# A change to a kernel

A Trainium2 kernel in Tile. Each change is traced through the code before it is run; then its result is given, and at the end why.

## The inputs

From the reference program:

~~~python
kernel_name = 'mk_flamingo_gated_d2_seqx_r4_b9a48d'
~~~

The reference program's inputs, by name, type and shape:

~~~text
x: float32 [16, 112, 256]
ctx_1024: float32 [16, 375, 256]
g_xattn: float32 [2]
g_ffn: float32 [2]
L0_xattn_Wq: float32 [16, 256, 16]
L0_xattn_bq: float32 [16, 16]
L0_xattn_Wk: float32 [16, 256, 16]
L0_xattn_bk: float32 [16, 16]
L0_xattn_Wv: float32 [16, 256, 16]
L0_xattn_bv: float32 [16, 16]
L0_xattn_Wo: float32 [256, 256]
L0_xattn_bo: float32 [256]
L0_ffn_router_w: float32 [256, 14]
L0_ffn_rms_w: float32 [14, 256]
L0_ffn_w1: float32 [14, 256, 512]
L0_ffn_w2: float32 [14, 512, 256]
L0_ffn_rms_w_s: float32 [2, 256]
L0_ffn_w1_s: float32 [2, 256, 512]
L0_ffn_w2_s: float32 [2, 512, 256]
L1_xattn_Wq: float32 [256, 256]
L1_xattn_bq: float32 [256]
L1_xattn_Wk: float32 [256, 256]
L1_xattn_bk: float32 [256]
L1_xattn_Wv: float32 [256, 256]
L1_xattn_bv: float32 [256]
L1_xattn_Wo: float32 [256, 256]
L1_xattn_bo: float32 [256]
L1_ffn_router_w: float32 [4, 256]
L1_ffn_rn_g: float32 [256]
L1_ffn_rn_b: float32 [256]
L1_ffn_w1: float32 [4, 256, 512]
L1_ffn_ln_g: float32 [4, 512]
L1_ffn_ln_b: float32 [4, 512]
L1_ffn_w2: float32 [4, 512, 256]
L1_ffn_on_g: float32 [256]
L1_ffn_on_b: float32 [256]
~~~

## The kernel

This version passes the check below. Parts that the changes do not touch are left out, as marked.

~~~python
from contextlib import ExitStack
import concourse.bass as bass
import concourse.tile as tile
from concourse import mybir
from concourse.masks import make_identity
from concourse._compat import with_exitstack
F32 = mybir.dt.float32
I32 = mybir.dt.int32
AF = mybir.ActivationFunctionType
ALU = mybir.AluOpType
AX = mybir.AxisListType
PSUM = bass.MemoryType.PSUM
P = 128
B, TQ, S, D = 16, 112, 375, 256
KD = D // P
N = B * TQ
NT = N // P
# ... lines 18 to 28 left out
ND = 4
NR = NT - ND
R0 = ND // 2
TILES1 = 2 * NR + E1 - 1
# ... lines 33 to 48 left out
def tile_flamingo(
    ctx: ExitStack, tc: tile.TileContext,
    x, ctxT, ctxN, wq0, wk0, wv0, wo0, wq1, wk1, wv1, wo1, cols, rows,
    router0, router1, wr, wr1, w1s, w2s, out,
):
    nc = tc.nc
    const = ctx.enter_context(tc.tile_pool(name="const", bufs=1))
    keep = ctx.enter_context(tc.tile_pool(name="keep", bufs=1))
# ... lines 57 to 84 left out
    nc.sync.dma_start(out=rows_sb[:, :NROWS], in_=rows.to_broadcast([P, NROWS]))
# ... lines 86 to 97 left out
    written.enter_context(tc.manual_schedule())
    ident = const.tile([P, P], F32, tag="ident", name="ident")
    make_identity(nc, ident)
    bits_i = const.tile([P, 2], I32, tag="bits_i", name="bits_i")
    nc.gpsimd.iota(bits_i, pattern=[[0, 2]], base=0, channel_multiplier=1)
    nc.vector.tensor_scalar(bits_i[:, 1:2], bits_i[:, 0:1], HP - 1, None, ALU.bitwise_and)
    nc.vector.tensor_scalar(bits_i[:, 0:1], bits_i[:, 0:1], HD, None, ALU.bitwise_and)
    spots = const.tile([P, 4], F32, tag="spots", name="spots")
    nc.vector.tensor_copy(spots[:, 1:2], bits_i[:, 1:2])
    nc.vector.tensor_scalar(spots[:, 0:1], spots[:, 1:2], float(HD), None, ALU.is_equal)
    nc.vector.tensor_scalar(spots[:, 1:2], spots[:, 1:2], 0.0, None, ALU.is_equal)
    nc.vector.tensor_scalar(spots[:, 2:4], spots[:, 0:2], -1.0, 1.0, ALU.mult, ALU.add)
    halves = const.tile([P, 2], F32, tag="halves", name="halves")
    nc.vector.tensor_copy(halves[:, 1:2], bits_i[:, 0:1])
    nc.vector.tensor_scalar(halves[:, 1:2], halves[:, 1:2], HD**-1.5, None, ALU.mult)
    nc.vector.tensor_scalar(halves[:, 0:1], halves[:, 1:2], -1.0, HD**-0.5, ALU.mult, ALU.add)
    eps = const.tile([P, 1], F32, tag="eps", name="eps")
    nc.vector.memset(eps, EPS)
    roots = const.tile([P, 2], F32, tag="roots", name="roots")
    nc.gpsimd.memset(roots[:, 0:1], -0.5)
    nc.gpsimd.memset(roots[:, 1:2], 0.5)
    revi = const.tile([P, ER], F32, tag="revi", name="revi")
    ones = const.tile([P, P], F32, tag="ones", name="ones")
    below = const.tile([P, P], F32, tag="below", name="below")
    marks_i = const.tile([P, 48], I32, tag="marks_i", name="marks_i")
    marks = const.tile([P, 48], F32, tag="marks", name="marks")
    below_e = const.tile([P, 2, ER, ER], F32, tag="below_e", name="below_e")
    euler = const.tile([P, 1], F32, tag="euler", name="euler")
    lanes_i = const.tile([P, P], I32, tag="lanes_i", name="lanes_i")
    lanes = const.tile([P, P], F32, tag="lanes", name="lanes")
    tokens_i = const.tile([P, NT], I32, tag="tokens_i", name="tokens_i")
    tokens = const.tile([P, NT], F32, tag="tokens", name="tokens")
    def tables():
        for e in range(ER):
            nc.gpsimd.memset(revi[:, e : e + 1], float(ER - e))
        yield
        nc.gpsimd.memset(ones, 1.0)
        nc.gpsimd.affine_select(
            out=below, in_=ones, pattern=[[1, P]], compare_op=ALU.is_gt, fill=0.0, base=0,
            channel_multiplier=-1,
        )
        nc.gpsimd.iota(marks_i, pattern=[[1, 48]], base=0, channel_multiplier=0)
        nc.vector.tensor_copy(marks, marks_i)
        yield
        for h, (value, op) in enumerate(((float(P), ALU.is_gt), (1.0, ALU.is_ge))):
            nc.gpsimd.memset(below_e[:, h, :, :], value)
            nc.gpsimd.affine_select(
                out=below_e[:, h, :, :], in_=below_e[:, h, :, :], pattern=[[1, ER], [-1, ER]],
                compare_op=op, fill=0.0, base=0, channel_multiplier=0,
            )
        nc.gpsimd.memset(euler, 2.718281828459045)
        yield
        nc.gpsimd.iota(lanes_i, pattern=[[1, P]], base=0, channel_multiplier=0)
        nc.vector.tensor_copy(lanes, lanes_i)
        nc.gpsimd.iota(tokens_i, pattern=[[P, NT]], base=0, channel_multiplier=1)
        nc.vector.tensor_copy(tokens, tokens_i)
        yield
    dram = ctx.enter_context(tc.tile_pool(name="dram", bufs=1, space=bass.MemoryType.DRAM))
# ... lines 156 to 162 stand in the diff
        nc.scalar.activation(tg, rows_sb[:, 4 * D : 4 * D + 4], AF.Tanh)
    def gated(j):
        g = (0, 1, 3, 3)[j]
        nc.vector.tensor_scalar(
            rowsg[:, j, :], rows_sb[:, j * D : (j + 1) * D], tg[:, g : g + 1], None, ALU.mult
        )
    def stats_of(mv, i, src):
        st = work.tile([P, 6], F32, tag="bnst", name="bnst")
        nc.vector.bn_stats(st, src)
        nc.vector.bn_aggr(mv[:, i, :], st)
    def small(name, w=NT):
        return work.tile([P, w], F32, tag=name, name=name, bufs=2)
    def power(out, src, add, to):
        nc.gpsimd.tensor_scalar(out, src, add, None, ALU.add)
        shape = list(out.shape)
        nc.gpsimd.tensor_tensor(
            out, out, roots[:, int(to > 0)].unsqueeze(1).to_broadcast(shape), ALU.pow
        )
    def transposed(pool, tag, mv, scale):
        xT = keep.tile([P, KD, N], F32, tag="xT", name="xT")
        for i in range(0, NT, 2):
            pt = pool.tile([P, KD, 2, P], F32, tag=tag, name="ptx")
            for j in range(2):
                xn = work.tile([P, D], F32, tag="xn1", name="xn", bufs=2)
                nc.vector.tensor_scalar(
                    xn, x_sb[:, i + j, :], mv[:, i + j, 0:1], scale[:, i + j : i + j + 1],
                    ALU.subtract, ALU.mult,
                )
                for k in range(KD):
                    nc.tensor.transpose(pt[:, k, j, :], xn[:, k * P : (k + 1) * P], ident)
            nc.scalar.copy(
                xT[:, :, i * P : (i + 2) * P], pt.rearrange("p k j t -> p k (j t)")
            )
        return xT
    def at_once(parts):
        while True:
            try:
                next(parts)
            except StopIteration as end:
                return end.value
    def two_largest(wk, lg, e, nt):
        sh = [P, nt, e]
        def full(name, shape=sh):
            return wk.tile(shape, F32, tag=f"{name}{e}_{nt}", name=name, bufs=1)
        ohs, tmp, left = full("ohs", [P, nt, 2, e]), full("tmp"), full("left")
        rev = revi[:, ER - e : ER].unsqueeze(1).to_broadcast(sh)
        tops = []
        for r in range(2):
            top, first = full(f"top{r}", [P, nt]), full(f"first{r}", [P, nt])
            tops.append(top)
            nc.vector.tensor_reduce(top, lg, AX.X, ALU.max)
            nc.vector.tensor_tensor(tmp, lg, bc(top, sh), ALU.is_equal)
            nc.vector.tensor_tensor(tmp, tmp, rev, ALU.mult)
            nc.vector.tensor_reduce(first, tmp, AX.X, ALU.max)
            nc.vector.tensor_tensor(ohs[:, :, r, :], tmp, bc(first, sh), ALU.is_equal)
            if r == 0:
                nc.vector.scalar_tensor_tensor(left, ohs[:, :, 0, :], -3e38, lg, ALU.mult, ALU.add)
                lg = left
                yield
        return ohs, tops
    def gates_of(wk, lg, tops, e, nt, tiny, scale, powers=False):
        sh = [P, nt, e]
        n = nt * e
        both = wk.tile([P, n + nt], F32, tag=f"g{e}_{nt}", name="g", bufs=1)
        total = wk.tile([P, nt], F32, tag=f"gs{e}_{nt}", name="gs", bufs=1)
# ... lines 228 to 230 left out
        if powers:
            yield
            nc.gpsimd.tensor_tensor(both, euler.to_broadcast([P, n + nt]), both, ALU.pow)
        else:
            nc.scalar.activation(both, both, AF.Exp)
        yield
        nc.vector.tensor_reduce(total, g, AX.X, ALU.add)
        nc.vector.scalar_tensor_tensor(total, total, tiny, second, ALU.mult, ALU.add)
        nc.vector.tensor_scalar(total, total, 1.0, None, ALU.add)
# ... lines 240 to 242 left out
        gates = keep.tile([P, nt, 2], F32, tag=f"gates{e}_{nt}", name="gates")
# ... lines 244 to 246 left out
    added = {}
    def zeroed(wk, e, nt):
        for name, n in (("both", nt + 3), ("line0", nt + 9), ("line1", nt + 9)):
            t = wk.tile([P, n, e], F32, tag=f"{name}{e}", name=name, bufs=1)
            nc.gpsimd.memset(t, 0.0)
            added.setdefault(e, []).append(t)
    def places(wk, pool, tag, ohs, e, n, nt=NT):
        def full(name, shape, dtype=F32):
            return wk.tile(shape, dtype, tag=f"{name}{e}", name=name, bufs=1)
        both, *lines = added[e]
        nc.vector.tensor_add(both[:, 2 : nt + 2, :], ohs[:, :, 0, :], ohs[:, :, 1, :])
        w = nt + 1
# ... lines 259 to 262 left out
        yield
        before = pool.tile([P, nt + 1, e], F32, tag=tag, name="before")
        nc.tensor.matmul(before, below, both[:, 2 : 2 + w, :], start=True, stop=False)
        nc.tensor.matmul(before, ones, lines[1][:, 8 : 8 + w, :], start=False, stop=True)
        yield
        own_i = full("own_i", [P, e], I32)
        nc.vector.tensor_scalar(own_i, before[:, nt, :], float(P - 1), None, ALU.add)
        nc.vector.tensor_scalar(own_i, own_i, 7, None, ALU.arith_shift_right)
        own = full("own", [P, e])
        nc.vector.tensor_copy(own, own_i)
        sh = [P, 2, e, e]
        up = full("up", sh)
# ... lines 275 to 277 left out
        ends = full("ends", [P, 2, e])
        nc.vector.tensor_reduce(ends, up, AX.X, ALU.add)
        past = full("past", [P, n, e])
# ... lines 281 to 283 left out
        owner = full("owner", [P, n])
        nc.vector.tensor_reduce(owner, past, AX.X, ALU.add)
        owner_i = keep.tile([P, n], I32, tag=f"owner_i{e}", name="owner_i")
        nc.vector.tensor_scalar(owner_i, owner, float(e - 1), None, ALU.min)
        total_i = keep.tile([P, 1], I32, tag=f"total_i{e}", name="total_i")
        nc.vector.tensor_copy(total_i, ends[:, 1, e - 1 : e])
        yield owner_i, total_i
        spot = full("spot", [P, nt, e])
        nc.vector.tensor_tensor(
            spot, before[:, :nt, :], ends[:, 0:1, :].to_broadcast([P, nt, e]), ALU.add
        )
        sh = [P, nt, 2, e]
        nc.vector.tensor_tensor(ohs, ohs, spot.unsqueeze(2).to_broadcast(sh), ALU.mult)
        at = full("at", [P, nt, 2])
        nc.vector.tensor_reduce(at, ohs, AX.X, ALU.add)
        at_i = keep.tile([P, nt, 2], I32, tag=f"at_i{e}", name="at_i")
        nc.vector.tensor_copy(at_i, at)
        return at_i
    def takers(wk, pool, tag, at_i, e, n, nt=NT, gates=None, room=None):
        def full(name, shape, dtype=F32):
            return wk.tile(shape, dtype, tag=f"{name}{e}", name=name, bufs=1)
        parts = []
        for name, op, by in (("lane", ALU.bitwise_and, P - 1), ("tile", ALU.arith_shift_right, 7)):
            t_i = full(f"{name}_i", [P, nt, 2], I32)
            nc.vector.tensor_scalar(t_i, at_i, by, None, op)
            t = full(name, [P, nt, 2])
            nc.vector.tensor_copy(t, t_i)
            parts.append(t)
        lane, tile_ = parts
        yield
        kinds = 1 if gates is None else 2
        if room is None:
            number = full("number", [P, nt, 2, kinds * n])
            heres = [full(f"here{j}", [P, 4, 2, P]) for j in range(2)]
        else:
            room = room()
            size = nt * 2 * kinds * n
            number = room[:, :size].rearrange("p (i r t) -> p i r t", i=nt, r=2)
            heres = [
                room[:, size + j * 8 * P : size + (j + 1) * 8 * P].rearrange(
                    "p (i r t) -> p i r t", i=4, r=2
                )
                for j in range(2)
            ]
        own = number[:, :, :, :n]
        sh = [P, nt, 2, n]
        nc.vector.tensor_tensor(
            own, marks[:, :n].unsqueeze(1).unsqueeze(1).to_broadcast(sh), bc(tile_, sh), ALU.is_equal
        )
        if gates is not None:
            nc.gpsimd.tensor_tensor(number[:, :, :, n:], own, bc(gates, sh), ALU.mult)
        yield
        nc.vector.tensor_tensor(
            own, own, tokens[:, :nt].unsqueeze(2).unsqueeze(3).to_broadcast(sh), ALU.mult
        )
        yield
        pn = pool.tile([P, kinds * n], F32, tag=tag, name="pn")
        def matched(i):
            w = min(4, nt - i)
            here = heres[i // 4 % 2][:, :w]
            sh = [P, w, 2, P]
            nc.vector.tensor_tensor(
                here, lanes.unsqueeze(1).unsqueeze(1).to_broadcast(sh),
                bc(lane[:, i : i + w, :], sh), ALU.is_equal,
            )
            return here
        def summed(i, here):
            for j in range(min(4, nt - i)):
                for r in range(2):
                    nc.tensor.matmul(
                        pn, here[:, j, r, :], number[:, i + j, r, :],
                        start=(i + j == 0 and r == 0), stop=(i + j == nt - 1 and r == 1),
                    )
        here = matched(0)
        for i in range(0, nt, 4):
            yield
            after = matched(i + 4) if i + 4 < nt else None
            summed(i, here)
            here = after
        yield
        taker = keep.tile([P, n], I32, tag=f"taker{e}", name="taker")
        nc.vector.tensor_copy(taker, pn[:, :n])
        if gates is None:
# ... lines 367 to 373 stand in the diff
        for i in range(NT):
            nc.gpsimd.tensor_add(x_sb[:, i, :], x_sb[:, i, :], rowsg[:, j, :])
    def out_proj(pool, tag, i, oT, wo_sb, g, mv):
        po = pool.tile([P, D], F32, tag=tag, name="po")
        for k in range(KD):
            nc.tensor.matmul(
                po, oT[:, k, i * P : (i + 1) * P], wo_sb[:, k, :],
                start=(k == 0), stop=(k == KD - 1),
            )
        nc.vector.scalar_tensor_tensor(
            x_sb[:, i, :], po, tg[:, g : g + 1], x_sb[:, i, :], ALU.mult, ALU.add
        )
        stats_of(mv, i, x_sb[:, i, :])
    blocks = [(t, min(4, NT - t)) for t in range(0, NT, 4)]
    mv0, mv1 = mv_tile("mv0"), mv_tile("mv1")
    def by_token(name):
        return keep.tile([P, NT], F32, tag=name, name=name)
    rstd0, rstd1, ms1, rt1, sc1 = (by_token(n) for n in ("rstd0", "rstd1", "ms1", "rt1", "sc1"))
    lg0 = keep.tile([P, NT, ER], F32, tag="lg0", name="lg0")
    def shared_weights(e):
        w = wpool.tile([P, WR1], F32, tag="w", name="w_sb")
        a = w[:, : KD * HID].rearrange("p (k h) -> p k h", k=KD)
        nc.sync.dma_start(out=a, in_=w1s[e].rearrange("(k p) h -> p k h", p=P))
        c = w[:, KD * HID : KD * HID + KH * D].rearrange("p (k d) -> p k d", k=KH)
        nc.sync.dma_start(out=c, in_=w2s[e].rearrange("(k p) d -> p k d", p=P))
        for k in range(KD):
            nc.gpsimd.tensor_scalar(a[:, k, :], a[:, k, :], col("rms", e * KD + k), None, ALU.mult)
        both.append((a, c))
    both = []
    def hidden_rows():
        return dense.tile([P, KH, 4 * P], F32, tag="hT", name="hT")
    def hidden_piece(new_bank, hT, e, t0, n, m):
        a = both[e][0]
        ph = new_bank()[:, : n * P]
        for k in range(KD):
            nc.tensor.matmul(
                ph, a[:, k, m * P : (m + 1) * P], xT[:, k, t0 * P : (t0 + n) * P],
                start=(k == 0), stop=(k == KD - 1),
            )
        nc.scalar.activation(hT[:, m, : n * P], ph, AF.Silu)
    def output_piece(new_bank, hT, e, t0, j):
        c, i = both[e][1], t0 + j
        py = new_bank()[:, :D]
        for m in range(KH):
            nc.tensor.matmul(
                py, hT[:, m, j * P : (j + 1) * P], c[:, m, :],
                start=(m == 0), stop=(m == KH - 1),
            )
        nc.vector.scalar_tensor_tensor(
            x_sb[:, i, :], py, tg[:, 2:3], x_sb[:, i, :], ALU.mult, ALU.add
        )
    pre = ctx.enter_context(tc.tile_pool(name="pre", bufs=1))
    wqk, wvo = wq0_sb, wk1_sb
    few = pre.tile([P, 2 * KD + 1 + E1], F32, tag="few", name="few")
    bqk, wqb, bb, rbias = few[:, :KD], few[:, KD : 2 * KD], few[:, 2 * KD : 2 * KD + 1], few[:, 2 * KD + 1 :]
    def product(bank, t, left, right, c):
        pw = bank()[:, :D]
        for k in range(KD):
# ... lines 432 to 447 left out
            spreads["at"] = work.tile([P, KD, D], F32, tag="xnp", name="spread", bufs=2)
# ... lines 449 to 461 left out
    def value_bias(bank):
        nc.vector.scalar_tensor_tensor(
            rowsg[:, 1, :], spread_out(bank, "bv1", lambda k: wo1_sb[:, k, :], D), tg[:, 1:2],
            rowsg[:, 1, :], ALU.mult, ALU.add,
# ... lines 466 to 472 left out
    with tc.tile_pool(name="a0", bufs=2) as a0, tc.tile_pool(
        name="a0_s", bufs=1, space=PSUM
    ) as ps_s, tc.tile_pool(name="a0_t", bufs=1, space=PSUM) as ps_t:
# ... lines 476 to 483 left out
        G = 4
# ... lines 485 to 551 left out
        def turned(i):
            pt = bank().rearrange("p (k j t) -> p k j t", k=KD, j=2)
            xn = xns.pop(i)
# ... lines 555 to 560 left out
        def scores(n):
# ... lines 562 to 564 left out
            t0 = (b % G) * TQ
            sps = [pair(h) for h in range(2)]
            for j in range(4):
                r = j * HP
                nc.tensor.matmul(
                    sps[j // 2][:TQ, j % 2, :S],
                    qt[r : r + HP, c, t0 : t0 + TQ], kt[r : r + HP, g, u, :],
# ... lines 572 to 579 left out
        def maxima(n):
            b, c = quads[n]
            t0 = (b % G) * TQ
# ... lines 583 to 585 left out
            nc.vector.tensor_tensor(qms[n], pm, qts[b // G][:, c, t0 : t0 + TQ], ALU.add)
        def turned_scores(n):
            b, c = quads[n]
            kt, qm = kts[b], qms.pop(n)
# ... lines 590 to 628 left out
        def second_turn(b):
            pt = bank()[:, : KD * TQ].rearrange("p (k t) -> p k t", k=KD)
            of = outs.pop(b)
            for k in range(KD):
                nc.tensor.transpose(pt[:, k, :], of[:, k * P : (k + 1) * P], ident[:TQ, :TQ])
            for k in range(KD):
                nc.vector.tensor_scalar(
                    oT[:, k, b * TQ : (b + 1) * TQ], pt[:, k, :], col("bv0", k), None, ALU.add
                )
        def project(i):
# ... lines 639 to 644 left out
            nc.vector.scalar_tensor_tensor(
                x_sb[:, i, :], po, tg[:, 0:1], x_sb[:, i, :], ALU.mult, ALU.add
            )
        def measured1(i):
            stats_of(mv1, i, x_sb[:, i, :])
            one = slice(i, i + 1)
            power(rstd1[:, one], mv1[:, i, 1:2], EPS, -0.5)
            nc.gpsimd.tensor_mul(ms1[:, one], rstd1[:, one], rstd1[:, one])
            nc.gpsimd.tensor_mul(ms1[:, one], ms1[:, one], mv1[:, i, 1:2])
            power(sc1[:, one], ms1[:, one], RMS_EPS, -0.5)
            nc.gpsimd.tensor_mul(sc1[:, one], sc1[:, one], rstd1[:, one])
            power(rt1[:, one], ms1[:, one], RMS_EPS, 0.5)
        def normed1(i):
            xns[i] = work.tile([P, D], F32, tag="xn1", name="xn1", bufs=2)
            nc.vector.tensor_scalar(
                xns[i], x_sb[:, i, :], mv1[:, i, 0:1], sc1[:, i : i + 1], ALU.subtract, ALU.mult
            )
            nc.sync.dma_start(out=xn_rows[i * P : (i + 1) * P, :], in_=xns[i])
        def turned1(i):
            xn = xns.pop(i)
            pt = bank()[:, :D].rearrange("p (k t) -> p k t", k=KD)
            for k in range(KD):
                nc.tensor.transpose(pt[:, k, :], xn[:, k * P : (k + 1) * P], ident)
            nc.scalar.copy(xT[:, :, i * P : (i + 1) * P], pt)
        def logits(i):
            pr = bank()[:, :ER]
            for k in range(KD):
                nc.tensor.matmul(
                    pr, xT[:, k, i * P : (i + 1) * P], router0_sb[:, k, :],
                    start=(k == 0), stop=(k == KD - 1),
                )
            nc.scalar.activation(lg0[:, i, :], pr, AF.Identity, scale=rt1[:, i : i + 1])
        quads = [(b, c) for b in range(B) for c in range(NQ)]
        last = len(quads)
        side = {}
        def at(step, where, f, *args):
            side.setdefault((step, where), []).append((f, args))
        hT = hidden_rows()
        pieces = [(hidden_piece, (bank, hT, 0, *blocks[0], m)) for m in range(KH)]
        pieces += [(output_piece, (bank, hT, 0, blocks[0][0], j)) for j in range(blocks[0][1])]
        for n, (f, args) in enumerate(pieces):
            at(last + 1 + n, 2, f, *args)
        for n, where, f, *args in (
            (1, 0, product, bank, wqk, wq1_sb, wk1_sb, 0),
            (2, 0, product, bank, wqk, wq1_sb, wk1_sb, 1),
            (2, 3, spread, "bk1", 0),
            (2, 3, spread, "bv1", 1),
            (3, 3, spread, "rn_b", 0),
            (3, 0, column, bank, bqk, wk1_sb, "bq1", 0),
            (4, 0, column, bank, bqk, wk1_sb, "bq1", 1),
            (5, 0, column, bank, wqb, wq1_sb, "bk1", 0),
            (5, 0, product, bank, wvo, wv1_sb, wo1_sb, 0),
            (6, 0, column, bank, wqb, wq1_sb, "bk1", 1),
            (6, 0, product, bank, wvo, wv1_sb, wo1_sb, 1),
            (7, 0, value_bias, bank),
            (8, 0, query_bias, bank),
            (8, 0, router_bias, bank),
        ):
            at(last + n, where, f, *args)
        def blank():
            z = work.tile([P, D], F32, tag="xn1", name="zero", bufs=2)
# ... lines 706 to 711 stand in the diff
        at(1, 1, gate_tanh)
        at(9, 3, blank)
        for j in range(4):
            at(2 + j // 2, 3, gated, j)
        at(8, 3, shared_weights, 0)
        at(10, 3, shared_weights, 1)
        for i in (0, 2):
            at(4 + i // 2, 3, biased, i)
        for i, n in ((4, 2), (6, 6), (8, 14), (10, 18), (12, 22)):
            at(n, 3, measured, i)
            at(n + 2, 3, normed0, i)
            at(n + 3, 1, turned, i)
            at(n + 3, 3, biased, i)
        at(0, 1, queries, 0, 1)
        at(0, 2, values, 0, 0)
        for b in range(B):
            n0 = b * NQ
            if b + 2 < B:
                at(n0, 0, context, b + 2)
            at(n0, 0, keys, b, 1)
            at(n0, 2, values, b, 1)
            at(n0 + 1, 0, values, b, 2)
            if b + 1 < B:
                at(n0 + 2, 0, keys, b + 1, 0)
                at(n0 + 3, 2, values, b + 1, 0)
            if b % G >= G - 2 and b + 2 < B:
                at(n0 + 3, 0, queries, (b // G + 1) * G, b % G - (G - 2))
            at(n0 + NQ + 2, 2, first_turn, b)
            at(n0 + NQ + 3, 1, second_turn, b)
        for i in range(NT):
            b = ((i + 1) * P - 1) // TQ + 1
            n = (b + 1) * NQ + 1 if b < B else b * NQ + 3
            at(n, 2, project, i)
            at(n, 3, measured1, i)
            at(n + 2, 3, normed1, i)
            at(n + 3, 1, turned1, i)
            at(n + 4, 1, logits, i)
        warm = single(1)
        def warmed(n):
            nc.tensor.matmul(
                warm[:, : n * P], ident, ident.unsqueeze(1).to_broadcast([P, n, P]),
                start=True, stop=True,
            )
        for _ in range(3):
            warmed(4)
        for t in mzs:
            nc.gpsimd.memset(t, 0.0)
        for t in vas:
            nc.gpsimd.memset(t, 0.0)
            nc.gpsimd.memset(t[:, :, :, HD : HD + 1], 1.0)
        for i in (0, 2):
            for j in range(2):
                stats_of(mv0, i + j, x_sb[:, i + j, :])
            nc.scalar.activation(
                rstd0[:, i : i + 2], mv0[:, i : i + 2, 1], AF.Sqrt, bias=eps
            )
            nc.vector.reciprocal(rstd0[:, i : i + 2], rstd0[:, i : i + 2])
        nc.vector.tensor_scalar(bqs, col("bq0", 0, NQ), HD**-0.5, None, ALU.mult)
        for u in range(2):
            nc.vector.tensor_scalar(
                bks[:, :, u], col("bk0", 0, KD), spots[:, 2 + u : 3 + u], spots[:, u : u + 1],
                ALU.mult, ALU.add,
# ... lines 774 to 778 left out
        place.update(at=1)
# ... lines 780 to 782 left out
        place.update(at=0)
# ... lines 784 to 789 left out
        for n in range(max(side)[0] + 1):
# ... lines 791 to 794 left out
            if n - 2 in pTs:
                apply(n - 2, pTs.pop(n - 2))
# ... lines 797 to 805 left out
    def routed(first, end, wp, sb, ps_h, ps_y, ps_x):
        def routed_in(t):
# ... lines 808 to 811 left out
            nc.sync.dma_start(out=w, in_=wr[bass.ds(e, 1)].rearrange("o p w -> p (o w)"))
            g = sb.tile([P, D], F32, tag="xg", name="xg_sb", bufs=4)
            nc.gpsimd.indirect_dma_start(
                out=g, out_offset=None, in_=xn_rows,
                in_offset=bass.IndirectOffsetOnAxis(ap=taker[:, t : t + 1], axis=0),
# ... lines 817 to 856 left out
    with tc.tile_pool(name="f0", bufs=3) as f0, tc.tile_pool(
        name="f0_h", bufs=3, space=PSUM
    ) as ps_h, tc.tile_pool(name="f0_y", bufs=3, space=PSUM) as ps_y, tc.tile_pool(
        name="f0_x", bufs=2, space=PSUM
    ) as ps_x:
# ... lines 862 to 867 left out
        def run(units, after=lambda n: None):
            prev = None
            for n, (e, t0, w) in enumerate([*units, (None, None, None)]):
                if e is not None:
                    hT = hidden_rows()
                    for m in range(KH):
                        hidden_piece(h_bank, hT, e, t0, w, m)
# ... lines 875 to 879 left out
                prev = (hT, e, t0, w)
        units = [(e, t0, w) for t0, w in blocks for e in range(ES)]
        first, rest = [units[2], units[1], units[3]], units[4:]
        found = {}
        def route(n):
# ... lines 885 to 890 left out
            if n == 1:
                found["taker"] = at_once(
                    takers(f0, ps_x, "x", found["at"], ER, TILES0)
                )
        run(first, route)
        at_i, owner_i, taker, total_i = (found[name] for name in ("at", "owner", "taker", "total"))
# ... lines 897 to 899 left out
    with tc.If(total > OFTEN0):
        with tc.tile_pool(name="g0w", bufs=2) as g0w, tc.tile_pool(name="g0", bufs=2) as g0, tc.tile_pool(
            name="g0_h", bufs=2, space=PSUM
        ) as g0_h, tc.tile_pool(name="g0_y", bufs=2, space=PSUM) as g0_y, tc.tile_pool(
# ... lines 904 to 910 left out
    with tc.tile_pool(name="a1", bufs=2) as a1, tc.tile_pool(
        name="a1_mm", bufs=3, space=PSUM
    ) as ps_mm, tc.tile_pool(name="a1_s", bufs=2, space=PSUM) as ps_s, tc.tile_pool(
        name="a1_t", bufs=1, space=PSUM
    ) as ps_t, tc.tile_pool(name="a1_o", bufs=2, space=PSUM) as ps_o:
# ... lines 916 to 924 left out
        ys = {}
        def fetch(i):
            for r in range(2):
                y = a1.tile([P, D], F32, tag="yb", name="yb", bufs=8)
                nc.gpsimd.indirect_dma_start(
                    out=y, out_offset=None, in_=yg,
                    in_offset=bass.IndirectOffsetOnAxis(ap=at_i[:, i, r : r + 1], axis=0),
                )
                ys[i, r] = y
        def combine(i):
            for r in range(2):
                nc.vector.scalar_tensor_tensor(
                    x_sb[:, i, :], ys.pop((i, r)), gates[:, i, r : r + 1], x_sb[:, i, :],
                    ALU.mult, ALU.add,
# ... lines 939 to 941 left out
            nc.vector.tensor_scalar(one, mv2[:, i, 1:2], EPS, None, ALU.add)
# ... lines 943 to 950 left out
        def turned2(i):
            pt = ps_s.tile([P, KD, P], F32, tag="s", name="ptx")
            xn = xns.pop(i)
# ... lines 954 to 960 left out
        def hidden(u):
            hTs[u] = hidden_rows()
            for m in range(KH):
                yield hidden_piece, (h_bank, hTs[u], *rest[u], m)
        def output(u):
            for j in range(rest[u][2]):
                yield output_piece, (y_bank, hTs[u], *rest[u][:2], j)
# ... lines 968 to 988 left out
        G = 4
# ... lines 990 to 1002 left out
        def scores1(b):
            ps = ps_s.tile([TQ, 512], F32, tag="s", name="ps1")
            t0 = (b % G) * TQ
# ... lines 1006 to 1010 left out
            for c in range(KD):
                nc.tensor.matmul(
                    ps[:, :S], qts[b // G][:, c, t0 : t0 + TQ], ctxs[b][:, c, :],
# ... lines 1014 to 1016 left out
            nc.vector.tensor_scalar(
                qb, ps[:, S : S + 1], bb[:TQ], D**-0.5, ALU.add, ALU.mult
# ... lines 1019 to 1022 left out
            nc.vector.scalar_tensor_tensor(top, mx, D**-0.5, qb, ALU.mult, ALU.add)
# ... lines 1024 to 1052 left out
        def project1(i):
# ... lines 1054 to 1061 left out
            nc.vector.scalar_tensor_tensor(
                x_sb[:, i, :], po, tg[:, 1:2], x_sb[:, i, :], ALU.mult, ALU.add
# ... lines 1064 to 1068 left out
        zeroed(f1, E1, NR)
# ... lines 1070 to 1072 left out
        dense_tiles = [*range(R0), *range(R0 + NR, NT)]
# ... lines 1074 to 1083 left out
        def normed3(i):
# ... lines 1085 to 1089 left out
            if i not in own_x:
                r = i - R0
                nc.sync.dma_start(out=xn1_rows[r * P : (r + 1) * P, :], in_=xns[i])
            nc.gpsimd.tensor_add(x_sb[:, i, :], x_sb[:, i, :], rowsg[:, 3, :])
        def turned3(i):
            pt = ps_mm.tile([P, KD, P], F32, tag="mm", name="ptr")
            xn = xns.pop(i)
# ... lines 1097 to 1103 left out
        def logits3(i):
# ... lines 1105 to 1109 left out
            nc.vector.scalar_tensor_tensor(
                lg1[:, i, :], pr, inv3[:, i : i + 1], rbias, ALU.mult, ALU.add
            )
        late = {}
        def at(step, where, f, *args):
            late.setdefault((step, where), []).append((f, args))
# ... lines 1116 to 1127 left out
        units = [(e, i) for e in range(E1) for i in dense_tiles[:R0]]
        ahead = len(units)
        units += [(None, t) for t in range(TILES1)]
        units += [(e, i) for i in dense_tiles[R0:] for e in range(E1)]
# ... lines 1132 to 1134 left out
        loads = [key_of(units[0]), key_of(units[R0])]
        sorted_ = {}
        def weights_in(key):
# ... lines 1138 to 1140 left out
            if kind == "t":
                e = nc.values_load(
                    sorted_["owner"][0:1, e : e + 1], engines=[mybir.EngineType.SP],
                    min_val=0, max_val=E1 - 1,
                )
                nc.sync.dma_start(out=w, in_=wr1[bass.ds(e, 1)].rearrange("o p w -> p (o w)"))
# ... lines 1147 to 1154 left out
        def rows_for(u):
            if u[0] is None and u not in asked:
                asked.add(u)
                g = ctx_pool.tile([P, KD, S], F32, tag="ctx", name="xg1_sb")[:, 0, :D]
                nc.gpsimd.indirect_dma_start(
                    out=g, out_offset=None, in_=xn1_rows,
                    in_offset=bass.IndirectOffsetOnAxis(
                        ap=sorted_["taker"][:, u[1] : u[1] + 1], axis=0
                    ),
                )
                rows_in[u] = g
        def unit_in(u):
            px = ps_t.tile([P, KD, P], F32, tag="t", name="px1")
            g = rows_in.pop(u)
            for k in range(KD):
                nc.tensor.transpose(px[:, k, :], g[:, k * P : (k + 1) * P], ident)
            xgs[u] = f1.tile([P, KD, P], F32, tag="xgT1", name="xgT1", bufs=3)
            nc.scalar.copy(xgs[u], px)
        def unit_hidden(u):
            w, x_u = weights[key_of(u)], xgs.pop(u) if u[0] is None else xrs[u[1]]
            ph = ps_mm.tile([P, HID], F32, tag="mm", name="ph1")
            for k in range(KD):
                nc.tensor.matmul(
                    ph, x_u[:, k, :], w[:, k * HID : (k + 1) * HID],
                    start=(k == 0), stop=(k == KD - 1),
                )
            mvh = f1.tile([P, 1, 2], F32, tag="mvh", name="mvh", bufs=4)
            stats_of(mvh, 0, ph)
            r = f1.tile([P, 2], F32, tag="rh", name="rh", bufs=4)
            nc.scalar.activation(r[:, 0:1], mvh[:, 0, 1:2], AF.Sqrt, bias=eps)
            hs[u] = ph, mvh, r
        def unit_normed(u):
            ph, mvh, r = hs.pop(u)
            nc.vector.reciprocal(r[:, 0:1], r[:, 0:1])
            z = turn_of("z", u)
            if u[0] is None:
                nc.vector.tensor_scalar(
                    z, ph, mvh[:, 0, 0:1], r[:, 0:1], ALU.subtract, ALU.mult
                )
            else:
                nc.vector.tensor_scalar(
                    r[:, 1:2], mvh[:, 0, 0:1], r[:, 0:1], -1.0, ALU.mult, ALU.mult
                )
                nc.scalar.activation(z, ph, AF.Identity, bias=r[:, 1:2], scale=r[:, 0:1])
            zs[u] = z
        def unit_turn(u):
            w, z = weights[key_of(u)], zs.pop(u)
            pt = ps_o.tile([P, KH, P], F32, tag="av", name="ptz")
            for m in range(KH):
                nc.tensor.transpose(pt[:, m, :], z[:, m * P : (m + 1) * P], ident)
            hT = turn_of("h", u).rearrange("p (m t) -> p m t", m=KH)
            c = KD * HID + KH * D
            for m in range(KH):
                nc.scalar.activation(
                    hT[:, m, :], pt[:, m, :], AF.Relu,
                    bias=w[:, c + KH + m : c + KH + m + 1], scale=w[:, c + m : c + m + 1],
                )
            h1s[u] = hT
        def unit_out(u):
            (e, i), w, hT = u, weights[key_of(u)], h1s.pop(u)
            py = ps_s.tile([P, D], F32, tag="s", name="py1")
            for m in range(KH):
                c = KD * HID + m * D
                nc.tensor.matmul(
                    py, hT[:, m, :], w[:, c : c + D], start=(m == 0), stop=(m == KH - 1)
                )
# ... lines 1221 to 1227 stand in the diff
                nc.scalar.mul(own, py, gate)
            else:
                nc.vector.scalar_tensor_tensor(own, py, gate, own, ALU.mult, ALU.add)
            if e == E1 - 1:
                to_end.append((i, own))
        gates_d = {}
        def dense_gates(i0, powers=False):
            sh = [P, R0, E1]
            lg = lg1[:, i0 : i0 + R0, :]
            ohs, tops = yield from two_largest(f1, lg, E1, R0)
            tops = yield from gates_of(f1, lg, tops, E1, R0, 1e-8, None, powers)
            g = f1.tile(sh, F32, tag="gates_d", name="gates_d")
            more = f1.tile(sh, F32, tag="more_d", name="more_d", bufs=1)
            nc.vector.tensor_tensor(g, ohs[:, :, 0, :], bc(tops[:, :, 0], sh), ALU.mult)
            nc.vector.tensor_tensor(more, ohs[:, :, 1, :], bc(tops[:, :, 1], sh), ALU.mult)
            nc.vector.tensor_add(g, g, more)
            for j in range(R0):
                gates_d[i0 + j] = g[:, j, :]
        def routing():
            lg = lg1[:, R0 : R0 + NR, :]
            ohs, tops = yield from two_largest(f1, lg, E1, NR)
            parts = places(f1, ps_t, "t", ohs, E1, TILES1, NR)
            next(parts)
            yield
            gating = gates_of(f1, lg, tops, E1, NR, 1e-8, None)
            next(gating)
            next(parts)
            yield
            sorted_["owner"] = next(parts)[0]
            yield
# ... lines 1258 to 1264 stand in the diff
                ),
            )
# ... lines 1267 to 1274 stand in the diff
            ending.append((i, y, r))
        def end_last():
            i, y, r = ending.pop(0)
            nc.vector.reciprocal(r, r)
            nc.vector.scalar_tensor_tensor(
                y, y, mv4[:, i, 0:1], rowsg[:, 2, :], ALU.subtract, ALU.mult
            )
            nc.vector.scalar_tensor_tensor(y, y, r, x_sb[:, i, :], ALU.mult, ALU.add)
            nc.sync.dma_start(out=out[i * P : (i + 1) * P, :], in_=y)
        def end_one():
            if to_end:
# ... lines 1286 to 1302 stand in the diff
            ((0, 0), (0, 1), *((n, 1) for n in range(1, 9))), 6
        ):
            at(n, where, tick, c)
        for n, (f, args) in enumerate([*output(2), *output(3)]):
            at(n, 0, f, *args)
        ps, pTs = {}, {}
        def attend(n):
            if n < B:
                ps[n] = scores1(n)
            if n + 2 < B:
                context(n + 2)
                context_rows(n + 2)
            if n == B - 2:
                for key in loads:
                    weights_in(key)
            if 0 <= n - 2 < B:
                apply1(n - 2, pTs.pop(n - 2))
            if n % G in (2, 3) and (n // G + 1) * G < B:
                queries1((n // G + 1) * G, n % G - 2)
        def attended(n):
            if n < B:
                ps[n] = divided(*ps[n])
            if 0 <= n - 1 < B:
                pTs[n - 1] = turn1(ps.pop(n - 1))
        opening = dense_gates(0)
        for n in range(3):
            at(R0 + 7 + n, 1, next, opening, None)
        for n in range(B):
            attend(n)
            beside(n, 0)
            attended(n)
            beside(n, 1)
# ... lines 1335 to 1345 stand in the diff
                next(parts, None)
        for j in range(steps):
            n = B + j
            attend(n)
            if j < len(units):
                unit_hidden(units[j])
            for u in units[j + 1 : j + 4]:
                if key_of(u) not in weights and (u[0] is not None or "owner" in sorted_):
                    weights_in(key_of(u))
            beside(n, 0)
            if j == ahead - 1:
                unit_in(units[ahead])
            if 0 <= j - 1 < len(units):
                unit_turn(units[j - 1])
            go_on(counts.get(j, (0, 0))[0])
            if "taker" in sorted_:
                for u in units[j + 1 : j + 6]:
                    rows_for(u)
            if j < len(units):
                unit_normed(units[j])
            if j >= ahead - 1:
                first = j + 2
                for u in units[first : j + 3]:
                    if u[0] is None:
                        unit_in(u)
            if 0 <= j - 2:
                unit_out(units[j - 2])
            attended(n)
            beside(n, 1)
            go_on(counts.get(j, (0, 0))[1])
            if ahead + 4 <= j < stored:
                if j - ahead in (4, 5, 9, 12):
                    next(gating, None)
# ... lines 1379 to 1389 stand in the diff
        several.close()
    written.close()
_ARGS = [
    "x", "ctxT", "ctxN", "wq0", "wk0", "wv0", "wo0", "wq1", "wk1", "wv1", "wo1", "cols", "rows",
    "router0", "router1", "wr", "wr1", "w1s", "w2s",
]
def kernel(**inputs):
    import numpy as np
    import concourse.bacc as bacc
    from concourse.bass_utils import run_bass_kernel_spmd
    a = {k: np.asarray(v) for k, v in inputs.items()}
    def split(w):
        return w.reshape(KD, P, -1).transpose(1, 0, 2)
    def heads(w):
        return w.transpose(1, 0, 2).reshape(D, NH * HD)
    def slots(w):
        z = np.zeros(w.shape[:-2] + (2, 2, 4, 2, HD), w.dtype)
        v = w.reshape(w.shape[:-2] + (2, 4, 2, HD))
        for u in range(2):
            z[..., u, :, u, :] = v[..., u, :]
        return z.reshape(w.shape[:-2] + (NQ * P,))
    def by_slot(w):
        v = w.reshape((2, 4, 2, HD) + w.shape[1:])
        return v.swapaxes(1, 2).reshape(w.shape)
    def rows_of(w):
        return w.reshape(w.shape[0], -1, P, w.shape[2]).transpose(0, 2, 1, 3).reshape(w.shape[0], P, -1)
    def columns(v, w):
        return v.reshape(w, P).T
    cols = np.concatenate(
        [
            columns(slots(a["L0_xattn_bq"]), NQ),
            columns(a["L0_xattn_bk"], KD),
            columns(by_slot(a["L0_xattn_bv"].reshape(D)), KD),
            columns(a["L1_xattn_bq"], KD),
            columns(a["L1_xattn_bk"], KD),
            columns(a["L1_xattn_bv"], KD),
            columns(a["L0_ffn_rms_w_s"], ES * KD),
            columns(a["L1_ffn_rn_g"], KD),
            columns(a["L1_ffn_rn_b"], KD),
        ],
        axis=1,
    )
    rows = np.concatenate(
        [
            a["L0_xattn_bo"], a["L1_xattn_bo"], a["L1_ffn_on_g"], a["L1_ffn_on_b"],
            a["g_xattn"], a["g_ffn"],
        ]
    )[None]
    laid = {
        "x": a["x"].reshape(N, D),
        "ctxT": a["ctx_1024"].reshape(B, S, KD, P).transpose(3, 0, 2, 1),
        "ctxN": a["ctx_1024"].reshape(B, NSC, SC, D).transpose(2, 0, 1, 3),
        "wq0": split(heads(a["L0_xattn_Wq"])),
        "wk0": split(heads(a["L0_xattn_Wk"])),
        "wv0": split(heads(a["L0_xattn_Wv"])),
        "wo0": split(by_slot(a["L0_xattn_Wo"])),
        "wq1": split(a["L1_xattn_Wq"]),
        "wk1": split(a["L1_xattn_Wk"]),
        "wv1": split(a["L1_xattn_Wv"]),
        "wo1": split(a["L1_xattn_Wo"].T),
        "cols": cols,
        "rows": rows,
        "router0": split(a["L0_ffn_router_w"]),
        "router1": split(a["L1_ffn_router_w"].T),
        "wr": np.concatenate(
            [rows_of(a["L0_ffn_w1"]), rows_of(a["L0_ffn_w2"]), rows_of(a["L0_ffn_rms_w"][..., None])],
            axis=2,
# ... lines 1457 to 1459 left out
        "wr1": np.concatenate(
            [rows_of(a["L1_ffn_w1"]), rows_of(a["L1_ffn_w2"])]
            + [a[n].reshape(E1, KH, P).transpose(0, 2, 1) for n in ("L1_ffn_ln_g", "L1_ffn_ln_b")],
            axis=2,
# ... lines 1464 to 1467 left out
    for name in _ARGS:
        v = np.ascontiguousarray(laid[name])
        arrays[f"in_{name}_dram"] = v
        args.append(
            nc.dram_tensor(
# ... lines 1473 to 1475 left out
    args.append(nc.dram_tensor("out_0_dram", (N, D), F32, kind="ExternalOutput").ap())
# ... lines 1477 to 1480 left out
~~~

## The check

Each version is built for the chip and then run in the instruction-level simulator with its race detector on. The run must end, and the outputs must be finite and agree with the reference within bounds. A version can fail by a data race, a semaphore race, a deadlock, NaN or inf, wrong values, a read of memory that it has not written, or a refusal by the build. The simulator fills memory that was never written with NaN and refuses most reads of bytes that still belong to an earlier tile. Tile gives a tile its slot at its first write; tiles of one tag take their slots in the order in which the code first writes them, while other ready work may be reordered; a deadlock over slots is found when the kernel is built. The race detector takes semaphore waits and drains, with what follows from them, as order. Queue order serves between TensorE's matmuls and transposes, except in the row-tile case below; on another engine it does not order a compute instruction's write after an earlier compute instruction's read, whatever the distance. It also counts as data races, when nothing orders them, two engines on one PSUM bank and 32-partition quadrant, reads included; two matmuls from different row tiles of one tiling mode into one bank and quadrant; and two Pool instructions in which different Q7 cores both read or both write the same 16 partitions, the cores being counted from each operand's start partition. A wait on an engine's compute instruction covers its earlier compute instructions. Most reads of SBUF or PSUM bytes last written under another tensor's name are refused, padding included.

## Change 1, to the kernel above

~~~diff
--- before.py
+++ after.py
@@ -156,7 +156,9 @@
     xn_rows = dram.tile([N, D], F32, tag="xn_rows", name="xn_rows")
     yg = dram.tile([TILES0 * P, D], F32, tag="yg", name="yg")
     xn1_rows = dram.tile([NR * P, D], F32, tag="xn1_rows", name="xn1_rows")
-    yg1 = dram.tile([TILES1 * P, D], F32, tag="yg1", name="yg1")
+    sums1 = [
+        dram.tile([(2 * NR + 1) * P, D], F32, tag=f"sums1_{j}", name="sums1") for j in range(2)
+    ]
     tg = const.tile([P, 4], F32, tag="tg", name="tg")
     rowsg = const.tile([P, 4, D], F32, tag="rowsg", name="rowsg")
     def gate_tanh():
@@ -367,7 +369,13 @@
             return taker
         of_rows = full("of_rows", [P, n])
         nc.vector.tensor_copy(of_rows, pn[:, n:])
-        return taker, of_rows
+        beyond = full("beyond", [P, n])
+        nc.vector.tensor_scalar(
+            beyond, of_rows, 0.0, tokens[:, nt : nt + 1], ALU.is_equal, ALU.mult
+        )
+        target = full("target", [P, n], I32)
+        nc.vector.tensor_tensor(target, beyond, taker, ALU.add)
+        return taker, of_rows, target
     def mv_tile(name):
         return work.tile([P, NT, 2], F32, tag="mv", name=name, bufs=2)
     def add_bias_rows(j):
@@ -706,6 +714,9 @@
             nc.gpsimd.memset(z, 0.0)
             for t in range(OFTEN0, TILES0):
                 nc.sync.dma_start(out=yg[t * P : (t + 1) * P, :], in_=z)
+            for t in sums1:
+                for i in range(NR):
+                    nc.sync.dma_start(out=t[i * P : (i + 1) * P, :], in_=z)
         filling = tables()
         for n in range(3, 8):
             at(n, 3, next, filling, None)
@@ -1221,7 +1232,13 @@
             if e is None:
                 y = rows_tile("yr1")
                 nc.vector.tensor_scalar(y, py, sorted_["rows"][:, i : i + 1], None, ALU.mult)
-                nc.sync.dma_start(out=yg1[i * P : (i + 1) * P, :], in_=y)
+                nc.gpsimd.indirect_dma_start(
+                    out=sums1[i % 2],
+                    out_offset=bass.IndirectOffsetOnAxis(
+                        ap=sorted_["target"][:, i : i + 1], axis=0
+                    ),
+                    in_=y, in_offset=None, compute_op=ALU.add,
+                )
                 return
             own, gate = acc[i], gates_d[i][:, e : e + 1]
             if e == 0:
@@ -1258,7 +1275,7 @@
             sorted_["at"] = at_once(parts)
             yield
             gates = at_once(gating)
-            sorted_["taker"], sorted_["rows"] = yield from takers(
+            sorted_["taker"], sorted_["rows"], sorted_["target"] = yield from takers(
                 f1, ps_t, "t", sorted_["at"], E1, TILES1, NR, gates,
                 lambda: keep.tile([P, KD, N], F32, tag="oT", name="tables").rearrange(
                     "p k n -> p (k n)"
@@ -1267,8 +1284,6 @@
         to_end, ending = [], []
         def end_first():
             i, y = to_end.pop(0)
-            if (i, 1) in ys:
-                nc.vector.tensor_add(y, y, ys.pop((i, 1)))
             stats_of(mv4, i, y)
             r = f1.tile([P, 1], F32, tag="rf", name="rf", bufs=4)
             nc.scalar.activation(r, mv4[:, i, 1:2], AF.Sqrt, bias=eps)
@@ -1286,17 +1301,14 @@
                 end_first()
             if len(ending) > 1 or ending and not to_end:
                 end_last()
-        def fetch1(i, r):
-            added = r == 1 and i % 2 == 1
-            if not added:
+        def fetch1(i):
+            t0 = (i - R0) * P
+            for r in range(2):
                 ys[i, r] = a1.tile([P, D], F32, tag="yb", name="yb1", bufs=8)
-            nc.gpsimd.indirect_dma_start(
-                out=ys[i, 0 if added else r], out_offset=None, in_=yg1,
-                in_offset=bass.IndirectOffsetOnAxis(
-                    ap=sorted_["at"][:, i - R0, r : r + 1], axis=0
-                ),
-                compute_op=ALU.add if added else ALU.bypass,
-            )
+                nc.sync.dma_start(out=ys[i, r], in_=sums1[r][t0 : t0 + P, :])
+        def whole1(i):
+            nc.gpsimd.tensor_add(ys[i, 0], ys[i, 0], ys.pop((i, 1)))
+            to_end.append((i, ys[i, 0]))
         for c in range(KD):
             queries1(0, c)
         for c, (n, where) in enumerate(
@@ -1335,11 +1347,6 @@
         parts, gating = routing(), dense_gates(R0 + NR, True)
         counts = {1: (1, 1), 2: (1, 1), 3: (1, 2), 4: (1, 1), 5: (1, 1), 6: (2, 0)}
         stored = ahead + TILES1 + 1
-        fetches = [(R0, 0), (R0 + 1, 0)]
-        for i in range(R0, R0 + NR):
-            if i + 2 < R0 + NR:
-                fetches.append((i + 2, 0))
-            fetches.append((i, 1))
         steps = len(units) + 2
         def go_on(k):
             for _ in range(k):
@@ -1379,11 +1386,13 @@
                 elif j % 3 == 0:
                     end_one()
             if j >= stored:
-                for i, r in [fetches.pop(0) for _ in range(min(5 if j == stored else 4, len(fetches)))]:
-                    fetch1(i, r)
-                    if r:
-                        to_end.append((i, ys[i, 0]))
-                for _ in range((0, 0, 1, 1, 2, 2, 2, 2, 2)[j - stored]):
+                k = j - stored
+                for i in range(2 * k, min(2 * k + 2, NR)):
+                    fetch1(R0 + i)
+                for i in range(2 * (k - 1), min(2 * k, NR)):
+                    if i >= 0:
+                        whole1(R0 + i)
+                for _ in range((0, 0, 1, 2, 2, 2, 2, 1, 1)[k]):
                     end_one()
         while to_end or ending:
             end_one()
~~~

### Trace

1. The diff, in order.
   - `yg1` goes. Two DRAM tiles `sums1_0/1` of `(2 * NR + 1) * P` = 21·128 = 2688 rows come in (N = 1792, NT = 14, NR = 10, R0 = 2).
   - `takers` adds `beyond` (F32) and `target` (I32) from `wk`, and returns three values.
   - `blank` stores `z` to rows 0..1279 of both sums, 20 more SP DMAs.
   - `unit_out` replaces the plain SP store with a Pool accumulating scatter into `sums1[i % 2]`.
   - `routing` stores `sorted_["target"]`.
   - `end_first` loses its DVE add.
   - `fetch1` becomes two plain SP loads into tag `yb` (bufs=8). `whole1` adds the two on Pool.
   - The `fetches` list goes. The tail schedule becomes two tokens a step, with new `end_one` counts.

2. Is `target` in range and unique? For a padded slot `of_rows` is a sum of zeros, so `is_equal` gives 1 and `tokens[:, nt : nt + 1]` gives 10·128 + p, from 1280 to 1407. A real token whose gate underflowed would get at most 1279 + 1407 = 2686, below 2688. Within one tile all rows belong to one expert, so no token repeats, and pads differ by lane. Indices are unique within each DMA, as the Trainium skill's DMA page demands for accumulate-add.

3. Are the new DVE operands legal? `tensor_scalar` takes an immediate and an fp32 `[P, 1]` pointer. `tokens` has 14 columns and column 10 is written by the iota and copy in `tables`. `target` adds F32 to I32, and values under 2688 are exact in fp32. Everything is in SBUF at partition 0. The layer-0 call returns before these lines, so its single result is unaffected.

4. Can two accumulates lose an addition? Tiles i and i+2 write the same DRAM tile, and the skill says an accumulate reads, then later writes, with nothing held between. Both name the whole tile `sums1[i % 2]` as `out`, so Tile sees write after write and puts a semaphore wait between them. `fetch1` reads the same tiles and is traced after the last routed `unit_out`: that unit has index ahead + TILES1 − 1 and comes out at j = ahead + TILES1 + 1 = `stored`, before the fetch in the same step. That order holds.

5. What does the scatter add onto? Rows 0..1279 were zeroed by `blank`. There are TILES1·128 slots, more than the 2560 assignments, so pads exist for any E1 > 1, and their rows 1280..1407 are outside `for i in range(NR)`. No printed line writes them before the accumulating DMA reads them. The sums there would be NaN, though `fetch1` never loads those rows. This is a real read of unwritten DRAM by an accumulating DMA.

6. Tail trips. The count tuple has nine entries and steps − stored = 2·E1 + 1, which fits E1 = 4: k = 0..8. Tokens are numbered 0..9, with `yb` tiles (t,r).
   - k=0: `fetch1(0)`, `fetch1(1)`: four tiles. `whole1` covers `range(-2, 0)`, both skipped. No `end_one`.
   - k=1: tokens 2 and 3 load; eight tiles. `whole1(0)` and `whole1(1)` free (0,1) and (1,1). Zero `end_one`. Live: (0,0), (1,0), and four of tokens 2 and 3, so six.
   - k=2: tokens 4 and 5 need four slots and two are free. Token 4 takes them. Token 5 is held until `whole1(2)` and `whole1(3)`, which are Pool work needing only loads already issued, so it proceeds. Then one `end_one`.

7. What does that one `end_one` free? It calls `end_first(0)`; `end_last` runs only with `len(ending) > 1` or an empty `to_end`. Tokens 1, 2, 3 are still in `to_end`. With `ending` empty before, nothing of `yb` is freed; with a dense tile left in it, only that dense tile ends. So (0,0) stays live after k=2 either way.

8. k=3: live are (0,0), (1,0), (2,0), (3,0) and four tiles of tokens 4 and 5: eight. `fetch1(6)` and `fetch1(7)` need four. `whole1(4)` and `whole1(5)` on Pool free two, which token 6 takes. Both tiles of token 7 then need the `y` of a finished token. Live at that point: (0,0) to (5,0), six, plus two of token 6; `whole1(6)` is only called at k=4 and itself follows later.

9. Who frees (0,0)? Its last reader is in `end_last`: `nc.sync.dma_start(out=out[i * P : (i + 1) * P, :], in_=y)`, with `y` the same tile `ys[0, 0]`. The earliest such call comes in the `end_one` calls of k=3, after both `fetch1` calls of k=3. Both the held load and the releasing store are on SP.

10. Could another release come first? `whole1(6)` at k=4 would free (6,1), a Pool instruction waiting only on token 6's loads. It gives one slot to (7,0). (7,1) needs one more: `whole1(7)` needs (7,1) itself, and no other `r == 1` tile is live. This corrects step 8: (7,0) may get a slot, but (7,1) may not. Every other live tile is an (t,0) whose release passes through an `end_last` store on SP, written after `fetch1(7)`.

11. Can SP issue that store ahead of the held load? The code runs under `written.enter_context(tc.manual_schedule())`, closed only by `written.close()` after the tail. Its name says each engine keeps the written order. Then the SP load of (7,1) waits for a store behind it on the same queue. With slots taken strictly in turn it is worse: the ninth tile (4,0) waits for (0,0) already at k=2. If SP could reorder ready work, the store would pass and the cycle would open.

12. Why did the former code not meet this? Its gathers were on Pool (`nc.gpsimd.indirect_dma_start`), while the releasing adds and stores were on DVE and SP. At k=2 it also asked for a ninth tile with eight live, but Pool alone was held and SP went on to the store. Moving the loads to SP removes that independence. That also shows a tail that counts on waiting for slots, not on having them free.

13. Remaining places. `whole1` reads two SBUF tiles in place on Pool, legal, with Tile waits on both loads. `z` has more readers but its tag `xn1` is only held longer. `ys.pop((i, 1))` matches its key, and the removed add in `end_first` is replaced by `whole1`.

14. Weighing. Two faults stand: a slot cycle on SP in the tail, which the build meets first if the manual schedule keeps SP's order, and the accumulate onto unwritten pad rows, met later in the run. The forecast is a deadlock over `yb` slots; the uncertainty is whether SP may reorder.

Verdict before the run: it deadlocks (chance of passing: 27 in 100).

### Result

The version deadlocked.

~~~text
DeadlockException: Deadlock detected!
Tile yb1_9779 (needed by I-9780, InstDMACopy from kernel.py::1308) is waiting for a slot of tag 'yb' of pool 'a1' (bufs=8); all of that tag's slots are held by yb1_9659, yb1_9663, yb1_9694, yb1_9698, yb1_9731, yb1_9735, yb1_9773, yb1_9777.
If the tiles on a line above must be live at the same time, raise bufs= for their tag or give some of them another tag.
  line 1486, in kernel: with tile.TileContext(nc) as tc:
~~~

## Trying a fix

Step 10 found it: `yb1_9779` is (7,1), needed by `I-9780`; the eight holders are (0,0) to (7,0). One store must precede (7,1), and three must precede (9,1); one more `end_one` at k=2 supplies both. Step 5's unwritten rows are mended too.

~~~diff
--- before.py
+++ after.py
@@ -716,5 +716,5 @@
                 nc.sync.dma_start(out=yg[t * P : (t + 1) * P, :], in_=z)
             for t in sums1:
-                for i in range(NR):
+                for i in range(2 * NR + 1):
                     nc.sync.dma_start(out=t[i * P : (i + 1) * P, :], in_=z)
         filling = tables()
@@ -1393,5 +1393,5 @@
                     if i >= 0:
                         whole1(R0 + i)
-                for _ in range((0, 0, 1, 2, 2, 2, 2, 1, 1)[k]):
+                for _ in range((0, 0, 2, 2, 2, 2, 2, 1, 1)[k]):
                     end_one()
         while to_end or ending:
~~~

Token 0 is now stored at k=2 and tokens 1 and 2 at k=3, so (7,1) and (9,1) each make exactly eight live tiles once Pool has released the earlier second halves. There is no spare slot, and the count assumes that the early dense tiles have likely ended by then. Zeroing all 21 row blocks of both sums covers every target with 22 more SP stores. The scatter itself is still untested. Chance of passing: 76 in 100.

The patched version passed the check.

The run confirms that the added `end_one` at k=2 puts SP's stores ahead of the held loads: this cures the slot cycle and keeps the change. It ties the tail more tightly to the finished tokens, with no spare slot. The count still rests on left-out lines for the early dense tiles. Zeroing all 21 row blocks was not tested alone, so its need is not proven. The patched version was not run on a chip.

## Why change 1 failed

A load that waits for a slot holds its queue, so no release that it needs, nor anything that such a release waits for, may stand behind it on that queue. This follows from the written order under `tc.manual_schedule()`, and the message bears it out. Before the change the gathers waited on Pool, while SP stayed free to issue the stores in `end_last`. The fault was one of order in the tail, and no ninth slot was needed.

On a chip. The build stops while the instructions are being ordered, so no program exists and nothing reaches a chip.

The trace in hindsight. The forecast was right, by the real cause: steps 9 to 11 decided it, and step 10 named the very tile, `(7,1)`. Step 8, "Both tiles of token 7 then need", was one tile, as step 10 corrected. Step 11's "the ninth tile (4,0) waits for (0,0) already at k=2" did not occur: token 4's first tile is among the holders. Step 14, "Two faults stand", is more than the runs show: one was a deadlock at the build, and the other had the rows of step 5 zeroed already. `fetch1` loads none of the rows from 1280 on, so NaN there would not reach the output. Step 2's "Indices are unique within each DMA" does not hold where a gate is exactly zero: such a token's target, 1280 + p plus its number, can equal a pad's row. Such a row is one that `fetch1` never loads, but the DMA page's demand for unique indices is broken there all the same. The trace stopped at the first cycle: the same counts put only two stores before (9,1), which needs three. E1 = 4 was fitted to the nine entries, since its line is left out. The result settles that SP did not pass the held load.

To carry over. When loads move onto the engine whose later store releases the same tag's slots, under a manual schedule, count live tiles at each load in written order, through to the last load, and check that no release it needs, nor anything that such a release waits for, is written behind it on that engine.
